# A change to a kernel

A Trainium2 kernel in raw Bass. Each change is traced through the code before it is run; then its result is given, and at the end why.

## The inputs

From the reference program:

~~~python
kernel_name = 'mk_xattn_seq_d2_seqx_r4_7123b8'
~~~

The reference program's inputs, by name, type and shape:

~~~text
x: float32 [8, 112, 512]
ctx_2048: float32 [8, 375, 512]
mask_Bx1xSxS2_ff0: float32 [8, 1, 112, 375]
L0_xattn_Wq: float32 [512, 512]
L0_xattn_bq: float32 [512]
L0_xattn_Wk: float32 [512, 128]
L0_xattn_bk: float32 [128]
L0_xattn_Wv: float32 [512, 128]
L0_xattn_bv: float32 [128]
L0_xattn_Wo: float32 [512, 512]
L0_xattn_bo: float32 [512]
L0_xattn_gamma: float32 [512]
L0_xattn_beta: float32 [512]
L1_xattn_ln1_scale: float32 [512]
L1_xattn_ln1_offset: float32 [512]
L1_xattn_wq1: float32 [512, 2048]
L1_xattn_bq1: float32 [2048]
L1_xattn_wk1: float32 [512, 2048]
L1_xattn_bk1: float32 [2048]
L1_xattn_wv1: float32 [512, 2048]
L1_xattn_bv1: float32 [2048]
L1_xattn_wo1: float32 [2048, 512]
L1_xattn_bo1: float32 [512]
L1_xattn_bias_k1: float32 [1, 1, 16, 128]
L1_xattn_bias_v1: float32 [1, 1, 16, 128]
L1_xattn_ln2_scale: float32 [512]
L1_xattn_ln2_offset: float32 [512]
L1_xattn_wq2: float32 [512, 2048]
L1_xattn_bq2: float32 [2048]
L1_xattn_wk2: float32 [512, 2048]
L1_xattn_bk2: float32 [2048]
L1_xattn_wv2: float32 [512, 2048]
L1_xattn_bv2: float32 [2048]
L1_xattn_wo2: float32 [2048, 512]
L1_xattn_bo2: float32 [512]
L1_xattn_bias_k2: float32 [1, 1, 16, 128]
L1_xattn_bias_v2: float32 [1, 1, 16, 128]
L1_xattn_ln_mlp_scale: float32 [512]
L1_xattn_ln_mlp_offset: float32 [512]
L1_xattn_w_fc1: float32 [512, 2048]
L1_xattn_b_fc1: float32 [2048]
L1_xattn_w_fc2: float32 [2048, 512]
L1_xattn_b_fc2: float32 [512]
~~~

## The kernel

This version passes the check below. Parts that the changes do not touch are left out, as marked.

~~~python
from contextlib import ExitStack
import concourse.bass as bass
from concourse import mybir
F32 = mybir.dt.float32
F32R = mybir.dt.float32r
ALU = mybir.AluOpType
ACT = mybir.ActivationFunctionType
AX_X = mybir.AxisListType.X
P = 128
B, L, S, D = 8, 112, 375, 512
HALVES = 2
HB = B // HALVES
T = HB * L
DC = D // P
SC = 3
KC = S // SC
SK = S + 1
NH0, HD0 = 32, 16
C0 = 4
HPC = NH0 // C0
KV2 = 2
ATT = 2
NH1, HD1 = 16, 128
G1 = 4
HPG = NH1 // G1
GW = HPG * HD1
NG = ATT * G1
MLPG = 4
# ... lines 29 to 32 left out
PJ, SCR, TP = 3, 2, 2
# ... lines 34 to 71 left out
def group_units(a, g):
# ... lines 73 to 79 left out
    for c in range(DC):
        names.append(("r", HB - 1, c))
        if g == G1 - 1 and c % 2 == 1:
            names.append(("x", NORMED_LAST[c // 2]))
    return names + [("v", 1, h) for h in range(HPG)] + [("o", 2), ("o", 3)]
PRE = [places(pre_units(half)) for half in range(HALVES)]
PRE_MID = [places(pre_mids(half)) for half in range(HALVES)]
# ... lines 87 to 93 stand in the diff
PJ_AT, MID_AT = [], []
pj_at, mid_at = 0, 0
for half in range(HALVES):
    at, mid = {"pre": pj_at}, {"pre": mid_at}
    at["l0"], mid["l0"] = at["pre"] + padded(len(PRE[half])), mid["pre"] + len(PRE[half])
    at["w0"], mid["w0"] = at["l0"], mid["l0"]
    pj_at, mid_at = at["w0"] + padded(HB), mid["w0"]
# ... lines 101 to 110 left out
    MID_AT.append(mid)
NT, NQUAD = C0 * HB * HPC, C0 * HB * HPC // 4
SC_A, SC_GU = NT, HB * HPG
SC_H = SC_A + NG * SC_GU
AUX = []
for n in range(NT):
    AUX += [L0_AT[n]] if n in L0_AT else []
# ... lines 118 to 129 stand in the diff
WB_H, WK_H = B_M + MLPG // 2, K_M + MLPG // 2
FREE_K = WK_H - 1
WO_H = 1 + NG + MLPG
# ... lines 133 to 136 left out
RAW_X = RAW_Q + DC
RAW_W0 = RAW_X + DC
RAW_A = RAW_W0 + DC
RAW_GU = 4 * DC
# ... lines 141 to 154 left out
AT_ON = HB * S
AT_OT = AT_ON + P + 1
NAT = 2 * SC * D
NQ = NAT // DC
RH = DC * HPG * L2
V0 = 1 + 2 * HD0
VB = SC * 8 * V0
def xattn_program(nc, x, x_t, ctx_t, mask, wq0, wk0, wv0, wo0, wq, wk, wv, wo, w1, w2,
# ... lines 163 to 166 left out
    q_dram = nc.dram_tensor("queries0_scratch", (HALVES, C0, HPC, 2, 2, HD0, T), F32, kind="Internal").ap()
    rows8_dram = nc.dram_tensor("bias_rows_scratch", (2, NG, GW), F32, kind="Internal").ap()
    nat_dram = nc.dram_tensor("nat_scratch", (B, P, NAT), F32, kind="Internal").ap()
    with ExitStack() as ctx:
        def sb(name, shape, dt=F32):
            return ctx.enter_context(nc.sbuf_tensor(name, shape, dt))
        def sem(name):
            return ctx.enter_context(nc.semaphore(name))
# ... lines 175 to 179 left out
        qo = sb("qo", [P, 2 * HPG, T], F32R)
# ... lines 181 to 197 left out
        ln_cur, neg_max, inv_sum = few[:, 0:8], few[:, 8:16], few[:, 16:24]
# ... lines 199 to 208 left out
        o_t = xacc[0:V0, AT_OT:AT_OT + T]
        o_nat = xacc[:, AT_ON:AT_ON + P].rearrange("p (h d) -> p h d", d=HD0)
# ... lines 211 to 215 left out
        ot0 = [rr[:, i * C0 * T:(i + 1) * C0 * T].rearrange("p (c t) -> p c t", c=C0) for i in range(2)]
        at_pt0 = 2 * C0 * T
        pt0 = [[pt_hi[:], pt_lo[:]],
# ... lines 219 to 221 left out
        q0_split = [rr[:, at_q0 + e * T:at_q0 + (e + 1) * T] for e in range(2)]
        k0_split = [[f[:, 2 * D + e * SK:2 * D + (e + 1) * SK] for e in range(2)] for f in flat["k"]]
        v0 = [t.rearrange("p (s k d) -> p s k d", s=SC, k=8) for t in
              [nat[:, b * VB:(b + 1) * VB] for b in range(HB - 1)] + [k_lo[:].rearrange("p h n -> p (h n)")[:, 0:VB]]]
        wk0_parts = [f[:, 0:D] for f in flat["k"]]
# ... lines 227 to 241 stand in the diff
        raw_ready = [sem("raw_ready0"), sem("raw_ready1")]
        raw_free = [sem("raw_free0"), sem("raw_free1")]
        q_scaled = sem("q_scaled")
        split_hi, raw_scaled = sem("split_hi"), sem("raw_scaled")
        w_ready = {n: sem(f"w{n}_ready") for n in "bko"}
        w_free = {n: sem(f"w{n}_free") for n in "bko"}
        tok_ready, ctx_ready = sem("tok_ready"), sem("ctx_ready")
        ctx_hi_ready = sem("ctx_hi_ready")
        ctx_in = [sem(f"ctx_in{b}") for b in range(HB)]
        ctx_copied = sem("ctx_copied")
        nat_out = [sem("nat_out0"), sem("nat_out1")]
        nat_in = [sem(f"nat_in{c}") for c in range(DC)]
# ... lines 254 to 260 stand in the diff
            sem("ln_chain"), sem("std_ready"), sem("xn_ready"), sem("ln_t"), sem("ln_hi"), sem("ln_par"))
        moments_ready, ln_inv = sem("moments_ready"), sem("ln_inv")
        ln_lo = sem("ln_lo")
        post_ln, bias_added, stats_ready = sem("post_ln"), sem("bias_added"), sem("stats_ready")
        post_inv = sem("post_inv")
        mask_in, bo_in, rows_ready, out_done = sem("mask_in"), sem("bo_in"), sem("rows_ready"), sem("out_done")
        x_in = [sem(f"x_in{b}") for b in range(HB)]
        setup_dma, setup_dve, setup_pool, setup_bv, bx_out = (
            sem("setup_dma"), sem("setup_dve"), sem("setup_pool"), sem("setup_bv"), sem("bx_out"))
        pool_passed, dve_passed, pe_passed, sp_passed, act_passed = (
            sem("pool_passed"), sem("dve_passed"), sem("pe_passed"), sem("sp_passed"), sem("act_passed"))
        first_ctx = [t[:, 0:DC * S].rearrange("p (c n) -> p c n", c=DC) for t in (xacc, probs_flat)]
        came = [[first_ctx[b % 2] for b in range(HB)], [ctx_lo[:, :, b, 0:S].bitcast(F32) for b in range(HB)]]
        rows8 = [t[:].rearrange("p h n -> p (h n)")[0:NG, i * GW:(i + 1) * GW].bitcast(F32)
                 for t, i in ((pt_hi, 0), (pt_hi, 1))]
        row8 = xacc[0:NG, 1536 + SK:1536 + SK + P]
        block = ctx.enter_context(nc.Block())
        @block.sync
        def _(sp):
            sp.dma_start(prm, prm_in).then_inc(setup_dma, 16)
            sp.dma_start(rows8_dram[0], bias_v).then_inc(rows8_in, 16)
            sp.dma_start(rows8_dram[1], bv).then_inc(rows8_in, 16)
            for c in range(C0):
                at = PRM_C + 4 + 3 * ((c - 1) % C0)
                bias0 = prm_in[0:KV2 * 2 * HD0, at:at + 1].rearrange("(k e d) n -> k e d n", k=KV2, e=2)[:, 0, :, :]
# ... lines 286 to 293 left out
            def load_rows(n, w, rows, cols):
                for c in range(DC):
                    load(n + c, w[rows + c * P:rows + (c + 1) * P, cols:cols + GW], (1, GW))
            for hf in range(HALVES):
# ... lines 298 to 302 left out
                def load_q(ag):
                    load_rows(base + RAW_A + ag * RAW_GU + DC, wq, ag // G1 * D, ag % G1 * GW)
# ... lines 305 to 311 left out
                def load_keys0(c, b):
                    if c == 0:
                        sp.wait_ge(k0_out[b % 2], (hf * 2 + b // 2 + 1) * 64)
                    else:
                        sp.wait_ge(sc_ready, hf * SC_H + (c - 1) * HB * HPC + (b + 1) * HPC)
                    sp.sem_inc(sp_passed, 1)
                    sp.dma_start(k_hi[:, b, :].bitcast(F32),
                                 k_dram[hf, b, 2 * c:2 * c + 2].rearrange("g r e d n -> (g r e d) n")).then_inc(k0_in[b], 16)
                def store_queries0(c, split, n):
                    sp.wait_ge(split, n)
# ... lines 322 to 338 stand in the diff
                    return at["pre"] + pre[name] + 1
# ... lines 340 to 342 left out
                load_rows(base, wk0, 0, 0)
                for i in range(2):
                    load(base + RAW_V + i, wv0[2 * i * P:(2 * i + 2) * P, :].rearrange("(c p) n -> p c n", p=P), (2, P))
                if hf == 0:
                    sp.wait_ge(rows8_in, 32)
                    sp.sem_inc(sp_passed, 1)
# ... lines 349 to 358 left out
                for c in range(DC):
                    load(base + RAW_X + c, x_t[c * P:(c + 1) * P, hf * T:(hf + 1) * T], (1, T))
# ... lines 361 to 363 left out
                if hf == 0:
                    store_nat(0, 1, pre_freed("n", 1, SC - 1))
                    store_keys0(1, *pre_split("k", 1))
# ... lines 367 to 374 stand in the diff
                    sp.wait_ge(setup_bv, 3 * HPG)
                    for r, f in enumerate((flat["o"][0], flat["o"][1], flat["o"][0])):
                        sp.dma_start(bx_dram[:, r, :], f[0:NG, :].bitcast(F32)).then_inc(bx_out, 16)
                    store_nat(0, 3, pre_freed("n", 3, SC - 1))
# ... lines 379 to 412 stand in the diff
                        for r, part in enumerate((pt_hi, pt_hi, pt_lo)):
                            sp.dma_start(ex[r * HPG:(r + 1) * HPG, cols].bitcast(F32),
                                         part[KC:KC + 1, :, (SC - 1) * L:SC * L].bitcast(F32)).then_inc(ex_in, 16)
# ... lines 416 to 419 left out
                    sp.sem_inc(sp_passed, 1)
# ... lines 421 to 448 left out
        def _(pool):
# ... lines 450 to 457 left out
            for s in raw_free:
                pool.sem_inc(s, 1)
            def split_free(n, shape, hi, lo, signal, k, done, keep=False, scaled=None):
# ... lines 461 to 465 left out
                pool.sem_inc(pool_passed, 1)
                if scaled is not None:
                    nc.gpsimd.tensor_scalar(src, src, SCALE1, 0.0, ALU.mult, ALU.add).then_inc(q_scaled, 1)
                    pool.wait_ge(q_scaled, scaled)
                nc.gpsimd.tensor_scalar(hi, src, 1.0, 0.0, ALU.mult, ALU.add).then_inc(split_hi, 1)
                pool.wait_ge(split_hi, n + 1)
                nc.gpsimd.tensor_tensor(lo, src, hi.bitcast(F32), ALU.subtract).then_inc(signal, k)
# ... lines 473 to 481 stand in the diff
                for c in range(DC):
                    slot = (n + c) % 2
                    src = raw[:, slot, :].rearrange("p (c r k e d) -> p c r k e d", c=C0, r=2, k=KV2, e=2)[:, :, 0, :, 0, :]
                    hi, lo = (f[:, c * P:(c + 1) * P].rearrange("p (c k d) -> p c k d", c=C0, k=KV2) for f in wk0_parts)
                    pool.wait_ge(raw_ready[slot], ((n + c) // 2 + 1) * 16)
                    nc.gpsimd.tensor_scalar(src, src, SCALE0, 0.0, ALU.mult, ALU.add).then_inc(raw_scaled, 1)
                    pool.wait_ge(raw_scaled, scaled + c + 1)
                    nc.gpsimd.tensor_scalar(hi, src, 1.0, 0.0, ALU.mult, ALU.add).then_inc(split_hi, 1)
                    pool.wait_ge(split_hi, n + c + 1)
                    nc.gpsimd.tensor_tensor(lo, src, hi.bitcast(F32), ALU.subtract).then_inc(w_ready["k"], 1)
                    pool.wait_ge(w_ready["k"], use * DC + c + 1)
                    pool.sem_inc(raw_free[slot], 1)
            def values0(n, use):
                for i in range(2):
                    hi, lo = (f[:, 2 * P * i:2 * P * (i + 1)].rearrange("p (c n) -> p c n", n=P) for f in wv0_parts)
                    split_free(n + i, (2, P), hi, lo, w_ready["k"], 2, use * DC + 2 * (i + 1))
            for hf in range(HALVES):
                base = hf * RAW_H
                use_b, use_k, free_k = hf * WB_H, hf * WK_H, hf * FREE_K
                pool.wait_ge(w_free["k"], free_k + 1)
# ... lines 502 to 506 left out
                for c in range(DC):
                    split_free(base + RAW_X + c, (1, T), h_hi[:, c, :], h_lo[:, c, :], tok_ready, 1, hf * DC + c + 1)
                    if hf == 0 and c == 0:
                        nc.gpsimd.memset(bx[:].bitcast(F32), 0.0)
# ... lines 511 to 524 stand in the diff
                    nc.gpsimd.tensor_tensor(xa[0:L, b, :], xa[0:L, b, :], tmp[0][0:L, :], ALU.add).then_inc(bias_added, 1)
                pool.wait_ge(bias_added, hf * 16 + HB)
                nl = hf * NL
                for b in range(HB):
# ... lines 529 to 531 left out
                    nc.gpsimd.tensor_scalar(tmp[0][0:L, :], xa[0:L, b, :], mean_var[0:L, b, 0:1],
                                            rstd[0:L, b:b + 1], ALU.subtract, ALU.mult).then_inc(xn_ready, 1)
                pool.wait_ge(post_ln, (hf + 1) * 2 * HB)
                for s in raw_free:
                    pool.sem_inc(s, 1)
# ... lines 537 to 543 left out
                for m in range(MLPG):
                    mb = base + RAW_M + m * 2 * DC
                    slot, use = w1_use(hf, m)
# ... lines 547 to 549 left out
        def _(pe):
# ... lines 551 to 555 left out
            def transpose(dst, src, parts):
                return nc.tensor.transpose(dst, src, ident[0:parts, 0:parts])
            def natural(half, b, base, k=1):
                pe.wait_ge(ctx_in[b], half * 16 + 16)
                for s in range(SC):
                    pe.wait_ge(pj_free, base + s + 1)
                    for c in range(DC):
                        last = transpose(pj[(base + s) % PJ][0:KC, c * P:(c + 1) * P],
# ... lines 564 to 593 left out
            for hf in range(HALVES):
                at, pre = PJ_AT[hf], PRE[hf]
                pjb = at["pre"]
                def keys0(b, bank, ready, free, n, chunks=range(DC)):
                    if chunks[0] == 0:
                        if hf == 0:
                            pe.wait_ge(ctx_ready, b + 1)
                        pe.wait_ge(free, n)
                        if b == 0:
                            pe.wait_ge(w_ready["k"], hf * WK_H * DC + DC)
                    for c in chunks:
                        last = three(bank[:, 0:SK], [f[:, c * P:(c + 1) * P] for f in wk0_parts],
                                     (ctx_hi[:, c, b, :], ctx_lo[:, c, b, :]), c == 0, c == DC - 1)
                    if chunks[-1] == DC - 1:
                        last.then_inc(ready, 1)
                def queries0(k, bank, ready, free, n, chunks=range(DC)):
                    if chunks[0] == 0:
                        pe.wait_ge(free, n)
                    for c in chunks:
                        if k == 0:
                            pe.wait_ge(w_ready["b"], hf * WB_H * DC + c + 1)
                            pe.wait_ge(tok_ready, hf * DC + c + 1)
                            pe.sem_inc(pe_passed, 1)
                        last = three(bank[:, 0:T], [w["b"][:, c, k * P:(k + 1) * P] for w in (w_hi, w_lo)],
                                     (h_hi[:, c, :], h_lo[:, c, :]), c == 0, c == DC - 1)
                    if chunks[-1] == DC - 1:
                        last.then_inc(ready, 1)
                def values_t(b):
# ... lines 622 to 627 left out
                    for c in range(DC):
                        last = three(pj[unit % PJ][:, 0:SK], [f[:, c * P:(c + 1) * P] for f in wv0_parts],
                                     (ctx_hi[:, c, b, :], ctx_lo[:, c, b, :]), c == 0, c == DC - 1)
                    last.then_inc(pj_ready, 1)
                def values(b):
# ... lines 633 to 636 left out
                    for s in range(SC):
                        last = transpose(pj[unit % PJ][0:KC, s * P:(s + 1) * P],
                                         vt[:, s * KC:(s + 1) * KC], P)
                    last.then_inc(pj_ready, 1 if b < HB - 1 else 1 + padded(len(pre)) - len(pre))
# ... lines 641 to 644 left out
                for name in pre_units(hf):
# ... lines 646 to 648 left out
                    elif name[0] == "k":
                        keys0(name[1], bank, pj_ready, pj_free, pjb + pre[name] + 1)
                    elif name[0] == "q":
                        queries0(0, bank, pj_ready, pj_free, pjb + pre[name] + 1)
                    elif name[0] == "vt":
# ... lines 654 to 685 stand in the diff
                    if s < SC - 1:
                        nc.tensor.matmul(first_rows, v[:, 0:1 + HD0], p_lo, start=False, stop=False)
# ... lines 688 to 705 stand in the diff
                for n in range(NT):
                    transpose0(n)
# ... lines 708 to 720 stand in the diff
                        weigh0(n // 4 - 1, n % 4 - 1)
                    if n >= 16 and n % 8 == 0:
                        out_transpose0((n - 16) // 8)
                out_transpose0(NT // 8 - 2)
                weigh0(NQUAD - 1, 0)
                weigh0(NQUAD - 1, 1)
                four_transpose0(NQUAD - 2)
# ... lines 728 to 741 stand in the diff
                        unit = gu["k", b, h]
                        pe.wait_ge(pj_free, gpj + unit + 1)
                        for c in range(DC):
                            if b == 0 and h == 0:
                                pe.wait_ge(w_ready["k"], use_k * DC + c + 1)
                            last = three(pj[unit % PJ][:, 0:SK],
                                         [w["k"][:, c, h * P:(h + 1) * P] for w in (w_hi, w_lo)],
                                         (ctx_hi[:, c, b, :], ctx_lo[:, c, b, :]), c == 0, c == DC - 1)
                        last.then_inc(pj_ready, 1)
# ... lines 751 to 757 left out
                    def transpose1(b, h):
# ... lines 759 to 761 left out
                        for s in range(SC):
                            last = transpose(tp[n % TP][0:KC + 1, s * L:(s + 1) * L],
                                             probs[0:L, h, s * KC:(s + 1) * KC + 1], L)
                        last.then_inc(tp_ready, 1)
                    def weigh1(b, c):
# ... lines 767 to 771 left out
                        for s in range(SC):
                            last = three(pj[unit % PJ][:, 0:T],
# ... lines 774 to 869 left out
        def _(act):
            def move(dst, src, ready, n, bias=None, mid=None):
                act.wait_ge(ready, n)
                if bias is None:
                    i = nc.scalar.activation(dst, src, ACT.Copy)
                else:
                    i = nc.scalar.activation(dst, src, ACT.Identity, bias=bias)
                if mid is not None:
                    i.then_inc(mid, 1)
# ... lines 879 to 928 left out
            for hf in range(HALVES):
                at, mid, pre = PJ_AT[hf], MID_AT[hf], PRE[hf]
# ... lines 931 to 946 left out
                def keys0(b, bank, ready, n, mid):
                    if hf * 2 + b // 2 > 0:
                        act.wait_ge(k0_out[b % 2], (hf * 2 + b // 2) * 64)
                    move(k0_split[b % 2][0], bank[:, 0:SK], ready, n, bias=bk0, mid=mid)
                def queries0(c, bank, ready, n, mid):
                    if hf * C0 + c > 0:
                        act.wait_ge(q0_out, (hf * C0 + c) * 64)
                    bias = PRM_C + (0 if c == 0 else 3 * c)
                    move(q0_split[0], bank[:, 0:T], ready, n, bias=prm[:, bias:bias + 1], mid=mid)
                    if c == C0 - 1:
                        act.sem_inc(w_free["b"], 1)
                for name in PRE_MID[hf]:
# ... lines 959 to 961 left out
                    elif name[0] == "k":
                        keys0(name[1], bank, pj_ready, pjb + pre[name] + 1, pj_mid)
                    elif name[0] == "q":
                        queries0(0, bank, pj_ready, pjb + pre[name] + 1, pj_mid)
                    elif name[0] == "vt":
# ... lines 967 to 982 stand in the diff
                for n in range(NT):
                    if n == 4:
                        for t in nat_out:
                            act.wait_ge(t, (hf + 1) * HB // 2 * 16)
                        if hf == 0:
# ... lines 988 to 1003 stand in the diff
                        act.sem_inc(w_free["k"], 1)
                    if n >= 16 and n % 8 == 0:
                        out0((n - 16) // 8)
                    if n == NT - 16:
# ... lines 1008 to 1014 left out
                act.wait_ge(exp_ready, hf * SC_H + SC_A + SCR)
# ... lines 1016 to 1018 left out
                def load_nat(b, c):
                    cols = slice(c * NQ, (c + 1) * NQ)
                    act.dma_start(nat[:, cols].bitcast(F32), nat_dram[hf * HB + b, :, cols]).then_inc(nat_in[c], 16)
                def rows_of(layer):
                    act.dma_start(tmp[2][0:L, :],
                                  rows_in[0:1, (layer + 3) * D:(layer + 4) * D].partition_broadcast(L)).then_inc(rows_ready, 16)
                def attend(a, g):
# ... lines 1026 to 1032 stand in the diff
                        move(k_hi[:, h, 0:S], pj[unit % PJ][:, 0:S], pj_ready, gpj + unit + 1,
                             bias=cur[:, 4 + h:5 + h], mid=pj_mid)
                        if b == HB - 1 and h == HPG - 1:
                            act.sem_inc(w_free["k"], 1)
# ... lines 1037 to 1161 left out
        def _(dve):
            def lo_of(dst, src, hi, mid, n, signal, k=1, bias=None):
                dve.wait_ge(mid, n)
                if bias is None:
                    i = nc.vector.tensor_tensor(dst, src, hi.bitcast(F32), ALU.subtract)
                else:
                    i = nc.vector.scalar_tensor_tensor(dst, src, bias, hi.bitcast(F32), ALU.add, ALU.subtract)
                i.then_inc(signal, k)
# ... lines 1170 to 1185 left out
            def scaled(nl, b, unit, pad=1):
# ... lines 1187 to 1218 left out
            def natural(half, b, base, mid0, k=1):
                for s in range(SC):
                    hi, lo = (stage_parts[b % 2][0:KC, :, e, s, :] for e in range(2))
                    lo_of(lo, pj[(base + s) % PJ][0:KC, :].rearrange("p (c n) -> p c n", c=DC), hi, pj_mid,
                          mid0 + s + 1, pj_free, k if s == SC - 1 else 1)
            def split_ctx(half, b, seen):
                if half == 1:
                    dve.wait_ge(pj_ready, seen)
                lo_of(ctx_lo[:, :, b, 0:S], came[half][b], ctx_hi[:, :, b, 0:S],
                      ctx_hi_ready, half * HB + b + 1, ctx_ready)
            nc.vector.memset(stage[0][96:P, :].bitcast(F32), 0.0)
            dve.wait_ge(setup_pool, 2)
            dve.sem_inc(pj_free, PJ)
# ... lines 1232 to 1238 stand in the diff
            nc.vector.tensor_scalar(bk0, bk0, SCALE0, None, ALU.mult).then_inc(setup_dve, 1)
            q1 = prm[:, 0:PRM_LN].rearrange("p (j e) -> p j e", e=16)[:, :, 0:HPG]
            nc.vector.tensor_scalar(q1, q1, SCALE1, None, ALU.mult).then_inc(setup_dve, 1)
            dve.wait_ge(setup_dve, 2)
            def extra_values():
                dve.wait_ge(setup_pool, 5)
                dve.wait_ge(rows8_in, 64)
                for h in range(HPG):
                    at, cols = h * GW + h * P, slice(h * P, (h + 1) * P)
                    if h > 0:
                        dve.wait_ge(setup_bv, 3 * h)
                    nc.vector.tensor_tensor(row8, rows8[0][:, cols], rows8[1][:, cols], ALU.subtract).then_inc(setup_bv, 1)
# ... lines 1251 to 1255 left out
            for hf in range(HALVES):
                at, mid, pre = PJ_AT[hf], MID_AT[hf], PRE[hf]
# ... lines 1258 to 1265 left out
                def keys0(b, bank, mid, n, free):
                    lo_of(k0_split[b % 2][1], bank[:, 0:SK], k0_split[b % 2][0], mid, n, free, bias=bk0)
                def queries0(c, bank, mid, n, free):
                    bias = PRM_C + (0 if c == 0 else 3 * c)
                    lo_of(q0_split[1], bank[:, 0:T], q0_split[0], mid, n, free, bias=prm[:, bias:bias + 1])
                def values_out(b):
                    hi, lo = (v0[b][0:KC, :, :, 1 + e * HD0:1 + (e + 1) * HD0] for e in range(2))
# ... lines 1273 to 1282 left out
                for name in pre_units(hf):
# ... lines 1284 to 1288 left out
                    elif name[0] == "q":
                        queries0(0, bank, pj_mid, midb + PRE_MID[hf][name] + 1, pj_free)
                    elif name[0] == "vt":
                        values_t_out(name[1])
                    elif name[0] == "v":
                        if hf == 0 and name[1] == 0:
                            empty_rows()
# ... lines 1296 to 1302 stand in the diff
                        probs[0:L, n % 4, 0:S], scores[n % SCR][0:L, 0:S], mask_v[:, n // HPC % HB, :], -1.0, 3.0e38,
# ... lines 1304 to 1325 stand in the diff
                    max0(n)
# ... lines 1327 to 1348 stand in the diff
                    dve.wait_ge(cur_ready, hf * CUR_H + ag + 1)
                    kb = cur[:, 8:12].unsqueeze(2)
                    nc.vector.tensor_copy(k_hi[:, :, S:SK], kb).then_inc(kbias_hi, 1)
                    dve.wait_ge(kbias_hi, hf * NG + ag + 1)
# ... lines 1353 to 1355 left out
                def attend(a, g):
                    ag = hf * NG + a * G1 + g
                    gpj, gmid = at["g", a, g], mid["g", a, g]
                    gu, gm = GU[a][g], GM[a][g]
                    nl = hf * NL + a
# ... lines 1361 to 1367 stand in the diff
                        lo_of(k_lo[:, h, 0:S], pj[gu[name] % PJ][:, 0:S], k_hi[:, h, 0:S], pj_mid,
                              gmid + gm[name] + 1, pj_free, bias=cur[:, 4 + h:5 + h])
                    def queries1(h):
                        name = ("q", h)
                        lo_of(qo_lo[:, h, :], pj[gu[name] % PJ][:, 0:T], qo_hi[:, h, :], pj_mid,
                              gmid + gm[name] + 1, pj_free, bias=cur[:, h:h + 1])
                    def max1(b, h):
                        n = b * HPG + h
                        dve.wait_ge(sc_ready, gsc + n + 1)
# ... lines 1377 to 1391 left out
                    def weigh1(b, c):
                        name, cols = ("r", b, c), slice(b % 2 * L, b % 2 * L + L)
# ... lines 1394 to 1396 left out
                    def values1(two, h):
                        name, cols = ("v", two, h), slice(two * L2, (two + 1) * L2)
# ... lines 1399 to 1517 left out
                    def keys1(h):
                        name = ("k", 0, h)
                        lo_of(k_lo[:, h, 0:S], pj[gu[name] % PJ][:, 0:S], k_hi[:, h, 0:S], pj_mid,
                              mid["g", 0, 0] + GM[0][0][name] + 1, pj_free, bias=cur[:, 4 + h:5 + h])
# ... lines 1522 to 1628 left out
~~~

## The check

Each version is built for the chip and then run in the instruction-level simulator with its race detector on. The run must end, and the outputs must be finite and agree with the reference within bounds. A version can fail by a data race, a semaphore race, a deadlock, NaN or inf, wrong values, a read of memory that it has not written, or a refusal by the build. The simulator fills memory that was never written with NaN and refuses most reads of bytes that still belong to an earlier tile. The race detector takes semaphore waits and drains, with what follows from them, as order. Queue order serves between TensorE's matmuls and transposes, except in the row-tile case below; on another engine it does not order a compute instruction's write after an earlier compute instruction's read, whatever the distance. It also counts as data races, when nothing orders them, two engines on one PSUM bank and 32-partition quadrant, reads included; two matmuls from different row tiles of one tiling mode into one bank and quadrant; and two Pool instructions in which different Q7 cores both read or both write the same 16 partitions, the cores being counted from each operand's start partition. A wait on an engine's compute instruction covers its earlier compute instructions. Most reads of SBUF or PSUM bytes last written under another tensor's name are refused, padding included.

## Change 1, to the kernel above

~~~diff
--- before.py
+++ after.py
@@ -87,7 +87,7 @@
 GU = [[places(group_units(a, g)) for g in range(G1)] for a in range(ATT)]
 GM = [[places([n for n in group_units(a, g) if n[0] not in "ox"]) for g in range(G1)] for a in range(ATT)]
 MID_GU = len(GM[0][0])
-L0_AT = {1: ("k", 2), 9: ("k", 3), 15: ("q", 1), 47: ("q", 2), 79: ("q", 3)}
+L0_AT = {1: ("k", 2), 5: ("k", 3), 12: ("q", 1), 44: ("q", 2), 76: ("q", 3)}
 MLP_U = [HPG + HB + SC, HPG + HB]
 MLP_O = [HPG + SC, HPG]
 MLP_PAD = [padded(n) - n for n in MLP_U]
@@ -118,12 +118,10 @@
     AUX += [("four", (n - 10) // 4)] if n >= 10 and n % 4 == 2 else []
     AUX += [("batch", (n - 16) // 8)] if n >= 16 and n % 8 == 0 else []
 AUX += [("batch", NT // 8 - 2), ("four", NQUAD - 2), ("four", NQUAD - 1), ("batch", NT // 8 - 1)]
-NAUX = 2
 AUX_UNIT = places(AUX)
 AUX_MID = places([name for name in AUX if name[0] != "four"])
 AUX_H, AUX_MID_H = len(AUX), len(AUX_MID)
-TP_A = TM_A = NT
-TP_H = TM_H = NT + NG * SC_GU
+TP_H = TM_H = NG * SC_GU
 O_H = NQUAD
 B_G, K_G = 1, 2
 B_M, K_M = B_G + 2 * NG, K_G + NG
@@ -227,15 +225,19 @@
         wv0_parts = [f[:, D:2 * D] for f in flat["k"]]
         stage = [rr[:, i * NAT:(i + 1) * NAT] for i in range(2)]
         stage_parts = [t.rearrange("p (c e s n) -> p c e s n", c=DC, e=2, s=SC) for t in stage]
-        pj = [ctx.enter_context(nc.psum_tensor(f"pj{i}", [P, 512], F32)) for i in range(PJ)]
+        pj_two = ctx.enter_context(nc.psum_tensor("pj_two", [P, 2, 512], F32))
+        pj2 = ctx.enter_context(nc.psum_tensor("pj2", [P, 512], F32))
+        pj = [pj_two[:, 0, :], pj_two[:, 1, :], pj2[:, :]]
         scores = [ctx.enter_context(nc.psum_tensor(f"scores{i}", [P, 512], F32)) for i in range(SCR)]
-        tp = [ctx.enter_context(nc.psum_tensor(f"tp{i}", [P, 512], F32)) for i in range(TP)]
+        tp_two = ctx.enter_context(nc.psum_tensor("tp_two", [P, 2, 512], F32))
+        tp = [tp_two[:, i, :] for i in range(TP)]
         o_ps = ctx.enter_context(nc.psum_tensor("o_ps", [P, 512], F32))
-        o_banks, aux = (o_ps, pj[PJ - 1]), pj[0:NAUX]
+        twos, aux = (tp_two, pj_two), pj2
         pj_ready, pj_mid, pj_free = sem("pj_ready"), sem("pj_mid"), sem("pj_free")
         sc_ready = sem("sc_ready")
         tp_ready, tp_mid, tp_free = sem("tp_ready"), sem("tp_mid"), sem("tp_free")
         o_ready, o_mid = sem("o_ready"), sem("o_mid")
+        two_ready, two_mid, two_free = sem("two_ready"), sem("two_mid"), sem("two_free")
         aux_ready, aux_mid, aux_free = sem("aux_ready"), sem("aux_mid"), sem("aux_free")
         max_ready, exp_ready = sem("max_ready"), sem("exp_ready")
         inv_ready, norm_ready = sem("inv_ready"), sem("norm_ready")
@@ -254,7 +256,7 @@
         ex_in, bx_in, rows8_in = sem("ex_in"), sem("bx_in"), sem("rows8_in")
         cur_ready, kbias_hi = sem("cur_ready"), sem("kbias_hi")
         k0_out, q0_out = [sem("k0_out0"), sem("k0_out1")], sem("q0_out")
-        k0_in, q0_in = [sem(f"k0_in{b}") for b in range(HB)], [sem(f"q0_in{kv}") for kv in range(KV2)]
+        k0_in, q0_in = [sem(f"k0_in{b}") for b in range(HB)], [sem(f"q0_in{b}") for b in range(HB)]
         o_inv, o_nat_ready = sem("o_inv"), sem("o_nat_ready")
         qh_done = sem("qh_done")
         ln_chain, std_ready, xn_ready, ln_t, ln_hi, ln_par = (
@@ -322,17 +324,20 @@
                     for r in range(2):
                         for e in range(2):
                             sp.dma_start(q_dram[hf, c, :, r, e, :, :], q0_split[e].bitcast(F32)).then_inc(q0_out, 16)
-                def load_queries0(c, kv):
-                    sp.wait_ge(q0_out, (hf * C0 + c + 1) * 64)
+                def load_queries0(c, b):
+                    if b == 0:
+                        sp.wait_ge(q0_out, (hf * C0 + c + 1) * 64)
                     if c > 0:
-                        sp.wait_ge(sc_ready, hf * SC_H + c * HB * HPC - 4 * (KV2 - 1 - kv))
-                    sp.sem_inc(sp_passed, 1)
-                    sp.dma_start(qo[64 * kv:64 * kv + 64, 4 * kv:4 * kv + 4, :].bitcast(F32),
-                                 q_dram[hf, c, 4 * kv:4 * kv + 4].rearrange("j r e d t -> (r e d) j t")).then_inc(q0_in[kv], 16)
+                        sp.wait_ge(sc_ready, hf * SC_H + (c - 1) * HB * HPC + (b + 1) * HPC)
+                    cols = slice(b * L, (b + 1) * L)
+                    for kv in range(KV2):
+                        sp.dma_start(qo[64 * kv:64 * kv + 64, 4 * kv:4 * kv + 4, cols].bitcast(F32),
+                                     q_dram[hf, c, 4 * kv:4 * kv + 4, :, :, :, cols].rearrange("j r e d t -> (r e d) j t")
+                                     ).then_inc(q0_in[b], 16)
                 def pre_split(*name):
                     return pj_free, at["pre"] + pre[name] + 1 + PJ
                 def aux_split(*name):
-                    return aux_free, hf * AUX_H + AUX_UNIT[name] + 1 + NAUX
+                    return aux_free, hf * AUX_H + AUX_UNIT[name] + 1
                 def load_row(n, w, c):
                     load(n + c, w[c * P:(c + 1) * P, 0:GW], (1, GW))
                 def pre_freed(*name):
@@ -367,8 +372,8 @@
                     load_keys0(0, 0)
                     load_keys0(0, 1)
                     store_queries0(0, *pre_split("q", 0))
-                    load_queries0(0, 0)
-                    load_queries0(0, 1)
+                    for b in range(HB):
+                        load_queries0(0, b)
                     sp.wait_ge(pj_free, pre_freed("n", 2, SC - 1) + PJ)
                     load_mask()
                     store_nat(0, 2, pre_freed("n", 2, SC - 1))
@@ -379,34 +384,30 @@
                 else:
                     store_queries0(0, *pre_split("q", 0))
                     load_keys0(0, 0)
-                    load_queries0(0, 0)
-                    load_queries0(0, 1)
+                    for b in range(HB):
+                        load_queries0(0, b)
                     store_keys0(1, *pre_split("k", 1))
                     load_keys0(0, 1)
                 for b in (2, 3):
                     store_keys0(b, *aux_split("k", b))
                     load_keys0(0, b)
-                    load_keys0(1, b - 2)
                 for c in range(1, C0):
                     store_queries0(c, *aux_split("q", c))
-                    load_keys0(c, 2)
-                    load_queries0(c, 0)
-                    load_keys0(c, 3)
-                    load_queries0(c, 1)
+                    for b in range(HB):
+                        load_keys0(c, b)
+                        load_queries0(c, b)
+                        if c == 3 and b == 1:
+                            load_q(0)
                     if c == 1:
+                        load_rows(base + RAW_W0, wo0, 0, 0)
                         if hf == 0:
                             sp.dma_start(ctx_dram, ctx_t[:, HB:B, :]).then_inc(ctx_copied, 16)
-                        load_rows(base + RAW_W0, wo0, 0, 0)
                     elif c == 2:
                         load_k(0)
-                    if c + 1 < C0:
-                        load_keys0(c + 1, 0)
-                        load_keys0(c + 1, 1)
-                load_q(0)
                 for ag in range(NG):
                     a, g = divmod(ag, G1)
                     gpj, unit = at["g", a, g], GU[a][g]
-                    gtp = hf * TP_H + TP_A + ag * SC_GU
+                    gtp = hf * TP_H + ag * SC_GU
                     def store_extra(b):
                         sp.wait_ge(tp_free, gtp + b * HPG + HPG + TP)
                         cols = slice(b % 2 * L, b % 2 * L + L)
@@ -473,9 +474,16 @@
                 pool.wait_ge(signal, done)
                 if not keep:
                     pool.sem_inc(raw_free[slot], 1)
-            def weights(n, name, free, use, keep=0, scaled=None):
-                pool.wait_ge(w_free[name], free + 1)
-                for c in range(DC):
+            def scale_outputs(hf, i):
+                pool.wait_ge(o_inv, hf * O_H + 2 * i + 2)
+                pool.wait_ge(aux_free, hf * AUX_H + AUX_UNIT["four", 2 * i + 1] + 1)
+                nc.gpsimd.tensor_tensor(o_nat[0:L], o_nat[0:L],
+                                        inv_sum[0:L, :].unsqueeze(2).broadcast_to([L, HPC, HD0]),
+                                        ALU.mult).then_inc(o_nat_ready, 1)
+            def weights(n, name, free, use, keep=0, scaled=None, chunks=range(DC)):
+                if chunks[0] == 0:
+                    pool.wait_ge(w_free[name], free + 1)
+                for c in chunks:
                     split_free(n + c, (1, GW), w_hi[name][:, c, :], w_lo[name][:, c, :], w_ready[name], 1,
                                use * DC + c + 1, c >= DC - keep, None if scaled is None else scaled + c + 1)
             def keys0(n, use, scaled):
@@ -511,14 +519,19 @@
                         nc.gpsimd.memset(ex[:].bitcast(F32), 0.0)
                         for f in flat["o"]:
                             nc.gpsimd.memset(f[0:NG, :].bitcast(F32), 0.0).then_inc(setup_pool, 1)
-                weights(base + RAW_W0, "o", hf * WO_H, hf * WO_H)
-                def queries1(ag, keep=0):
+                def queries1(ag, keep=0, chunks=range(DC)):
                     weights(base + RAW_A + ag * RAW_GU + DC, "b", use_b + B_G + 2 * ag, use_b + B_G + 2 * ag, keep,
-                            (hf * NG + ag) * DC)
-                def keys1(ag):
-                    weights(base + RAW_A + ag * RAW_GU, "k", free_k + 1 + ag, use_k + K_G + ag)
-                keys1(0)
-                queries1(0, keep=2)
+                            (hf * NG + ag) * DC, chunks=chunks)
+                def keys1(ag, chunks=range(DC)):
+                    weights(base + RAW_A + ag * RAW_GU, "k", free_k + 1 + ag, use_k + K_G + ag, chunks=chunks)
+                for i in range(NT // 8):
+                    scale_outputs(hf, i)
+                    if i in (3, 4):
+                        weights(base + RAW_W0, "o", hf * WO_H, hf * WO_H, chunks=range(2 * i - 6, 2 * i - 4))
+                    if i in (7, 8):
+                        keys1(0, range(2 * i - 14, 2 * i - 12))
+                    if i in (9, 10):
+                        queries1(0, keep=2, chunks=range(2 * i - 18, 2 * i - 16))
                 pool.wait_ge(bo_in, hf * 16 + 16)
                 for b in range(HB):
                     pool.wait_ge(x_in[b], hf * 16 + 16)
@@ -654,32 +667,34 @@
                         values_t(name[1])
                     elif name[0] == "v":
                         values(name[1])
-                sc0, tp0, o0, aux0 = hf * SC_H, hf * TP_H, hf * O_H, hf * AUX_H
+                sc0, two0, o0, aux0 = hf * SC_H, hf * NT // 2, hf * O_H, hf * AUX_H
                 def scores0(n):
                     c, b, j = n // (HB * HPC), n // HPC % HB, n % HPC
                     if n % HPC == 0:
                         pe.wait_ge(k0_in[b], (hf * C0 + c + 1) * 16)
-                    if b == 0 and j % 4 == 0:
-                        pe.wait_ge(q0_in[j // 4], (hf * C0 + c + 1) * 16)
+                        pe.wait_ge(q0_in[b], (hf * C0 + c + 1) * 32)
                     pe.wait_ge(max_ready, sc0 + n + 1)
                     nc.tensor.matmul(scores[n % SCR][0:L, 0:SK], qo[:, j, b * L:(b + 1) * L],
                                      k_hi[:, b, :], start=True, stop=True).then_inc(sc_ready, 1)
                 def transpose0(n):
+                    two, i = divmod(n, 2)
                     pe.wait_ge(exp_ready, sc0 + n + 1 + SCR)
-                    pe.wait_ge(tp_free, tp0 + n + 1)
+                    if i == 0 and two >= 2:
+                        pe.wait_ge(two_free, two0 + two - 1)
                     for s in range(SC):
-                        last = transpose(tp[n % TP][0:KC, s * L:(s + 1) * L],
+                        last = transpose(twos[two % 2][0:KC, i, s * L:(s + 1) * L],
                                          probs[0:L, n % 4, s * KC:(s + 1) * KC], L)
-                    last.then_inc(tp_ready, 1)
+                    if i == 1:
+                        last.then_inc(two_ready, 1)
                 def weigh0(u, s):
                     c, b, kv = u // (2 * HB), u // 2 % HB, u % 2
                     if s == 0:
-                        pe.wait_ge(tp_free, tp0 + 4 * u + 4 + TP)
-                        if u > 1:
-                            pe.wait_ge(o_mid, o0 + u - 1)
+                        pe.wait_ge(two_free, two0 + 2 * u + 2)
+                        if u > 0:
+                            pe.wait_ge(o_mid, o0 + u)
                     v = v0[b][0:KC, s, 2 * c + kv, :]
                     p_hi, p_lo = (t[0:KC, :, s * L:(s + 1) * L] for t in pt0[u % 2])
-                    all_rows, first_rows = (o_banks[u % 2][0:m, 0:T] for m in (V0, 1 + HD0))
+                    all_rows, first_rows = (o_ps[0:m, 0:T] for m in (V0, 1 + HD0))
                     if s == SC - 1:
                         nc.tensor.matmul(first_rows, v[:, 0:1 + HD0], p_lo, start=False, stop=False)
                     last = nc.tensor.matmul(all_rows, v, p_hi, start=(s == 0), stop=(s == SC - 1))
@@ -688,18 +703,15 @@
                     if s == SC - 1:
                         last.then_inc(o_ready, 1)
                 def four_transpose0(u):
-                    unit = AUX_UNIT["four", u]
                     pe.wait_ge(o_mid, o0 + u + 1)
-                    pe.wait_ge(aux_free, aux0 + unit + 1)
+                    pe.wait_ge(aux_free, aux0 + AUX_UNIT["four", u])
                     for h in range(4):
-                        last = transpose(aux[unit % NAUX][0:L, V0 * h:V0 * h + V0], o_t[:, h * L:(h + 1) * L], V0)
+                        last = transpose(aux[0:L, V0 * h:V0 * h + V0], o_t[:, h * L:(h + 1) * L], V0)
                     last.then_inc(aux_ready, 1)
                 def out_transpose0(i):
-                    unit = AUX_UNIT["batch", i]
                     pe.wait_ge(o_nat_ready, hf * C0 * HB + i + 1)
-                    pe.wait_ge(aux_free, aux0 + unit + 1)
-                    transpose(aux[unit % NAUX][:, 0:L],
-                              o_nat[0:L, :, :].rearrange("p h d -> p (h d)"), L).then_inc(aux_ready, 1)
+                    pe.wait_ge(aux_free, aux0 + AUX_UNIT["batch", i])
+                    transpose(aux[:, 0:L], o_nat[0:L, :, :].rearrange("p h d -> p (h d)"), L).then_inc(aux_ready, 1)
                 pe.wait_ge(pj_free, at["l0"] + PJ)
                 for n in range(4):
                     scores0(n)
@@ -708,13 +720,10 @@
                     if n + 4 < NT:
                         scores0(n + 4)
                     for step, name in L0_AT.items():
-                        unit = AUX_UNIT[name]
-                        place = name[1], aux[unit % NAUX], aux_ready, aux_free, aux0 + unit + 1
-                        if name[0] == "k" and n in (step - 1, step):
+                        if n in (step - 1, step):
                             i = 2 * (n - step + 1)
-                            keys0(*place, (i, i + 1))
-                        if name[0] == "q" and step - 4 < n <= step:
-                            queries0(*place, (n - step + 3,))
+                            make = keys0 if name[0] == "k" else queries0
+                            make(name[1], aux, aux_ready, aux_free, aux0 + AUX_UNIT[name], (i, i + 1))
                     if n >= 10 and n % 4 == 2:
                         four_transpose0((n - 10) // 4)
                     if n >= 5 and n % 4 >= 1:
@@ -728,14 +737,15 @@
                 weigh0(NQUAD - 1, 2)
                 four_transpose0(NQUAD - 1)
                 out_transpose0(NT // 8 - 1)
-                pe.wait_ge(aux_free, aux0 + AUX_H + NAUX)
+                pe.wait_ge(aux_free, aux0 + AUX_H)
+                pe.wait_ge(two_free, two0 + NT // 2)
                 for b in range(HB):
                     out_part(at["w0"], hf * WO_H, b, b, ot0, pad=3 if b == HB - 1 else 1)
                 def attend(a, g):
                     ag = hf * NG + a * G1 + g
                     gpj, gu = at["g", a, g], GU[a][g]
                     gsc = hf * SC_H + SC_A + (a * G1 + g) * SC_GU
-                    gtp = hf * TP_H + TP_A + (a * G1 + g) * SC_GU
+                    gtp = hf * TP_H + (a * G1 + g) * SC_GU
                     use_q = hf * WB_H + B_G + 2 * (a * G1 + g)
                     use_k, use_o = hf * WK_H + K_G + a * G1 + g, hf * WO_H + 1 + a * G1 + g
                     def keys1(b, h):
@@ -967,16 +977,16 @@
                         values_t(name[1])
                     elif name[0] == "v":
                         values(name[1])
-                sc0, tp0, o0, aux0 = hf * SC_H, hf * TP_H, hf * O_H, hf * AUX_H
+                sc0, two0, o0, aux0 = hf * SC_H, hf * NT // 2, hf * O_H, hf * AUX_H
                 def exps0(n):
                     act.wait_ge(max_ready, sc0 + n + 1 + SCR)
                     nc.scalar.activation(probs[0:L, n % 4, 0:S], probs[0:L, n % 4, 0:S], ACT.Exp,
                                          bias=neg_max[0:L, n % HPC:n % HPC + 1], scale=-1.0).then_inc(exp_ready, 1)
                 def outputs(u):
-                    move(o_t, o_banks[u % 2][0:V0, 0:T], o_ready, o0 + u + 1, mid=o_mid)
+                    move(o_t, o_ps[0:V0, 0:T], o_ready, o0 + u + 1, mid=o_mid)
                 def out0(i):
                     unit, (c, b) = AUX_UNIT["batch", i], divmod(i, HB)
-                    move(ot0[0][:, c, b * L:(b + 1) * L], aux[unit % NAUX][:, 0:L], aux_ready, aux0 + unit + 1,
+                    move(ot0[0][:, c, b * L:(b + 1) * L], aux[:, 0:L], aux_ready, aux0 + unit + 1,
                          bias=prm[:, PRM_C + 2 + 3 * c:PRM_C + 3 + 3 * c], mid=aux_mid)
                 for n in range(3):
                     exps0(n)
@@ -988,16 +998,18 @@
                             act.wait_ge(bx_out, 48)
                             act.sem_inc(w_free["o"], 1)
                         act.sem_inc(act_passed, 1)
-                    move(pt0[n // 4 % 2][0][0:KC, n % 4, :], tp[n % TP][0:KC, 0:SC * L], tp_ready,
-                         tp0 + n + 1, mid=tp_mid)
+                    if n >= 8 and n % 4 == 0:
+                        outputs((n - 8) // 4)
+                    if n % 2 == 1:
+                        two = n // 2
+                        move(pt0[n // 4 % 2][0][0:KC, n % 4 - 1:n % 4 + 1, :], twos[two % 2][0:KC, :, 0:SC * L],
+                             two_ready, two0 + two + 1, mid=two_mid)
                     if n + 3 < NT:
                         exps0(n + 3)
-                    if n >= 8 and n % 4 == 0:
-                        outputs((n - 8) // 4)
                     if n in L0_AT:
                         name, unit = L0_AT[n], AUX_UNIT[L0_AT[n]]
                         make = keys0 if name[0] == "k" else queries0
-                        make(name[1], aux[unit % NAUX], aux_ready, aux0 + unit + 1, aux_mid)
+                        make(name[1], aux, aux_ready, aux0 + unit + 1, aux_mid)
                     if n == 20:
                         for t in k0_out:
                             act.wait_ge(t, (hf + 1) * 2 * 64)
@@ -1026,7 +1038,7 @@
                     ag = hf * NG + a * G1 + g
                     gpj, gmid, gu = at["g", a, g], mid["g", a, g], GU[a][g]
                     gsc = hf * SC_H + SC_A + (a * G1 + g) * SC_GU
-                    gtp = hf * TP_H + TP_A + (a * G1 + g) * SC_GU
+                    gtp = hf * TP_H + (a * G1 + g) * SC_GU
                     nl = hf * NL + a
                     def keys1(b, h):
                         unit = gu["k", b, h]
@@ -1232,7 +1244,6 @@
             dve.sem_inc(max_ready, SCR)
             dve.sem_inc(exp_ready, SCR)
             dve.sem_inc(tp_free, TP)
-            dve.sem_inc(aux_free, NAUX)
             dve.sem_inc(ex_in, 16)
             nc.vector.memset(stage[1][96:P, :].bitcast(F32), 0.0)
             dve.wait_ge(setup_dma, 80)
@@ -1296,7 +1307,7 @@
                         if hf == 0 and name[1] == 2:
                             extra_values()
                         values_out(name[1])
-                sc0, tm0, aux0, am0 = hf * SC_H, hf * TM_H, hf * AUX_H, hf * AUX_MID_H
+                sc0, two0, aux0, am0 = hf * SC_H, hf * NT // 2, hf * AUX_H, hf * AUX_MID_H
                 def max0(n):
                     dve.wait_ge(sc_ready, sc0 + n + 1)
                     nc.vector.tensor_tensor_reduce(
@@ -1304,22 +1315,16 @@
                         ALU.add, ALU.min, neg_max[0:L, n % HPC:n % HPC + 1]).then_inc(max_ready, 1)
                 def sum_outputs(u):
                     unit, at_h = AUX_UNIT["four", u], 4 * (u % 2)
-                    four = aux[unit % NAUX][0:L, 0:4 * V0].rearrange("p (h x) -> p h x", x=V0)
+                    four = aux[0:L, 0:4 * V0].rearrange("p (h x) -> p h x", x=V0)
                     dve.wait_ge(aux_ready, aux0 + unit + 1)
                     nc.vector.reciprocal(inv_sum[0:L, at_h:at_h + 4], four[:, :, 0]).then_inc(o_inv, 1)
                     nc.vector.tensor_reduce(o_nat[0:L, at_h:at_h + 4, :],
                                             four[:, :, 1:V0].rearrange("p h (e d) -> p h d e", e=2),
                                             AX_X, ALU.add).then_inc(aux_free, 1)
-                def scale_outputs(i):
-                    dve.wait_ge(o_inv, hf * O_H + 2 * i + 2)
-                    dve.wait_ge(aux_free, aux0 + AUX_UNIT["four", 2 * i + 1] + 1 + NAUX)
-                    nc.vector.tensor_tensor(o_nat[0:L], o_nat[0:L],
-                                            inv_sum[0:L, :].unsqueeze(2).broadcast_to([L, HPC, HD0]),
-                                            ALU.mult).then_inc(o_nat_ready, 1)
                 def out0(i):
                     name, (c, b) = ("batch", i), divmod(i, HB)
                     hi, lo = (o[:, c, b * L:(b + 1) * L] for o in ot0)
-                    lo_of(lo, aux[AUX_UNIT[name] % NAUX][:, 0:L], hi, aux_mid, am0 + AUX_MID[name] + 1, aux_free,
+                    lo_of(lo, aux[:, 0:L], hi, aux_mid, am0 + AUX_MID[name] + 1, aux_free,
                           bias=prm[:, PRM_C + 2 + 3 * c:PRM_C + 3 + 3 * c])
                 dve.wait_ge(mask_in, hf * 16 + 16)
                 for n in range(4):
@@ -1327,22 +1332,21 @@
                 for n in range(NT):
                     if n + 4 < NT:
                         max0(n + 4)
-                    lo_of(pt0[n // 4 % 2][1][0:KC, n % 4, :], tp[n % TP][0:KC, 0:SC * L],
-                          pt0[n // 4 % 2][0][0:KC, n % 4, :], tp_mid, tm0 + n + 1, tp_free)
+                    if n % 2 == 1:
+                        two = n // 2
+                        hi, lo = (p[0:KC, n % 4 - 1:n % 4 + 1, :] for p in pt0[n // 4 % 2])
+                        lo_of(lo, twos[two % 2][0:KC, :, 0:SC * L], hi, two_mid, two0 + two + 1, two_free)
                     if n in L0_AT:
                         name = L0_AT[n]
                         make = keys0 if name[0] == "k" else queries0
-                        make(name[1], aux[AUX_UNIT[name] % NAUX], aux_mid, am0 + AUX_MID[name] + 1, aux_free)
+                        make(name[1], aux, aux_mid, am0 + AUX_MID[name] + 1, aux_free)
                     if n >= 10 and n % 4 == 2:
                         sum_outputs((n - 10) // 4)
-                        if n % 8 == 6:
-                            scale_outputs((n - 14) // 8)
                     if n >= 16 and n % 8 == 0:
                         out0((n - 16) // 8)
                 out0(NT // 8 - 2)
                 sum_outputs(NQUAD - 2)
                 sum_outputs(NQUAD - 1)
-                scale_outputs(NT // 8 - 1)
                 out0(NT // 8 - 1)
                 def group_operands(ag):
                     nc.vector.tensor_copy(cur[:], prm[:, ag * 16:(ag + 1) * 16]).then_inc(cur_ready, 1)
@@ -1361,7 +1365,7 @@
                     rows = hf * 64 + (a + 2) * 16
                     st = hf * ST_H + 2 * HB + (a * G1 + g) * HB
                     gsc = hf * SC_H + SC_A + (a * G1 + g) * SC_GU
-                    gtm = hf * TM_H + TM_A + (a * G1 + g) * SC_GU
+                    gtm = hf * TM_H + (a * G1 + g) * SC_GU
                     gg = ag * SC_GU
                     def keys1(b, h):
                         name = ("k", b, h)
~~~

### Trace

1. The diff in order:
   - `L0_AT` moves k3 to 5 and q1..q3 to 12, 44, 76.
   - `NAUX`, `TP_A` and `TM_A` go, and `TP_H` counts only the attend tiles.
   - PSUM becomes `pj_two`, `pj2`, two `scores`, `tp_two`, `o_ps`. New semaphores are `two_ready/mid/free`, and `aux` is `pj2` alone.
   - `q0_in` goes per batch b. `load_queries0` takes b and issues two DMAs.
   - SP reorders its loads: W0, `load_k(0)`, and `load_q(0)` inside c=3.
   - Pool takes `scale_outputs` from DVE and interleaves W0, k and q weights in chunks.
   - PE, ACT and DVE work on pairs of transposes. `outputs` moves earlier on ACT. The initial `aux_free` credit goes.

2. PSUM space. 2+1+2+2+1 = 8 banks of 2 KiB, exactly the eight the Trainium skill gives. `pj_two` and `tp_two` have 512 fp32 per row, so each `[:, i, :]` is one bank. Every single matmul or transpose stays in one bank. ACT and DVE read `[0:125, 2, 336]` over two banks, and the skill's page of advanced details says one instruction may read several PSUM banks. No refusal follows.

3. Pair ring. `transpose0(n)` writes `twos[two % 2]`, with the wait `two_free >= two0 + two - 1` for two >= 2.
   - n=4: two=2 needs 1, so pair 0 has been read by DVE.
   - n=64: two=32 needs 31, so pair 30 is done.
   - n=126: two=63 needs 62.

   ACT waits `two_ready` (raised on the second tile's last transpose, covering the first) and DVE waits `two_mid`, so ACT and DVE are not in one bank together. In half 1, two0=64, and PE already waited `two_free, two0 + NT // 2`.

4. Who owned these banks before? `pj_two` and `pj2` are covered by `pe.wait_ge(pj_free, at["l0"] + PJ)`. For `tp_two` in half 1 the old `tp_free` wait is gone. Its last readers are attend's splits into `pt`, whose result attend's weighing must wait for, but lines 767 to 771 are left out. On the way out, the waits on `AUX_H` and `two0 + NT // 2` cover pj and tp.

5. Single aux bank. NT=128. The AUX order is k2(1), k3(5), four0(10), q1(12), four1(14), batch0(16), four2(18), and so on. PE starts a split unit at step-1: 0, 4, 11, 43, 75. Does another aux unit fall between the halves of an accumulation? Fours sit at n%4=2 and batches at n%8=0: 42 and 46 around 43/44, and 74 and 78 around 75/76; at 44 and 76 there is no batch. None intrudes. PE waits `aux_free >= aux0 + unit`, all earlier units freed, with the credit removed consistently: `aux_split` uses unit+1, the end uses AUX_H. DVE is the only incrementer shown.

6. `pt0` reuse. Quad u+2 rewrites `pt0[u % 2]` from n=4u+9. ACT at n=4u+8 first runs `outputs(u)`, waiting `o_ready` u+1, which covers all reads by `weigh0(u)`. This move ahead of the pair copy is what makes the rewrite safe. DVE's lo follows through `two_mid`. `weigh0(u,0)` at n=4u+5 waits `two_free` 2u+2, raised at DVE n=4u+3.

7. Does `outputs` moved ahead of `exps0(n+3)` close a cycle? ACT n=8 waits weigh0(0), which PE finishes at n=7. That needs exps 7 (ACT n=4), scores0(11) with max 9 (DVE n=5), and lo of pair 2 behind ACT n=5. All precede ACT n=8. `weigh0(1,0)` at PE n=9 waits `o_mid` 1, from ACT n=8. No cycle; the same offsets hold at u=30.

8. `o_t` and `o_ps`. `outputs(u+1)` overwrites `o_t` after `o_ready` u+2, raised at PE n=4u+11; `four_transpose0(u)` ran at 4u+10, so its reading is covered. At the tail, `four_transpose0(30)` precedes `weigh0(31, 2)`. `weigh0(31,0)` needs `outputs(30)`, which the loop (last u=29) does not issue; lines 1008 to 1014, unchanged, hold the tail.

9. Pool `scale_outputs`. Operands `o_nat` and `inv_sum` are SBUF views, so Pool may touch them. It waits `o_inv` 2i+2 and `aux_free` for four(2i+1), which the reduce raises. `sum_outputs(2i+2)` next overwrites `o_nat`, after the aux_ready of four(2i+2) at n=8i+18; PE did batch i at 8i+16 after `o_nat_ready`. Pool's reads and writes and PE's read are therefore ordered before it. The tail order batch14, four30, four31, batch15 keeps this.

10. Can Pool block on weights while PE needs the next scale? Raw slots number two, and SP blocks on them.
   - W0: SP reaches it after sc_ready 32 (PE n=27). Two chunks load; Pool takes them after scale 3 (four7, n=38), then the other two load for i=4. PE needs scale 4 at n=48.
   - k: SP gets there after sc_ready 64 (n=59), with slots freed at i=4. Chunks 0, 1 go at i=7 (four15, n=70), the next two at i=8 (n=78).
   - q: after `load_queries0(3,1)`, sc_ready 80 (n=75) and q3 at n=76. Slots are freed at i=8; chunks go at i=9 (n=86) and i=10.

   `w_free["b"]` comes at ACT n=76, `w_free["k"]` around n=20.

11. Does SP's stall starve PE? While SP waits in W0, PE is within c=1, fully loaded. In `load_k(0)`, PE works to n=70 with c=2 loaded until score 95. In `load_q(0)`, the stall lasts to n=86; PE needs c=3, b=0 at n=92 (already loaded) and b=2 at n=108. ACT n=76 waits `q0_out` 192, from store(2), issued after n=44. The deadlock suspicion closes.

12. Query loads. 64 partitions by 4 by 112 on both sides; (r e d) still has stride T after slicing. Two DMAs give 32, PE waits `(hf * C0 + c + 1) * 32`. The next c's pair waits `sc_ready` for (c-1,b), after PE's previous q0_in wait and after its reads, so increments cannot mix. The same rule protects `k_hi[:, b]`. Removing `sem_inc(sp_passed)` leaves the waits.

13. Other counts. `gtp`, `gtm` and `TP_H` drop the NT terms together, and the L0 loop no longer raises `tp_*`. `probs` slot n%4 is rewritten only after `sc_ready` of n+4, behind `transpose0(n)` on PE.

14. The riskiest new access is Pool's in-place scaling of `o_nat` between two DVE writers. It is closed by `pe.wait_ge(o_nat_ready, ...)` before a batch transpose that precedes the next four in the aux order. No fault was found on the printed lines; the remaining doubt is in left-out tails. The forecast is a pass.

Verdict before the run: it passes the check (chance of passing: 77 in 100).

### Result

The version passed the check. It also gave the right result on a Trainium2 chip.

## Why change 1 passed

A near version failed with a data race:

~~~text
PsumBankConflict: PSUM bank conflict (core 0): PE WRITE(pj2) and the earlier Activation READ(pj2) both use PSUM bank 2, partitions 0-31, and nothing orders them: the earlier instruction is Activation instruction #67 and engine PE is only synchronized with Activation instructions through #65.
Prior Instruction I-21655 : ACT Activation wait:S[aux_ready]>=6 out=[dt.float32r@rr_set:[[7168, 128], [1, 112]]] in=[dt.float32@pj2_set+264:[[512, 128], [1, 112]], dt.float32@prm_set+170:[[264, 128], [1, 1]], 1, 0] func=ActivationFunctionType.Identity  update:S[aux_mid]++1
[cut]
~~~

From that version to this one (the hunks that bear on the fault; 3 others are left out):

~~~diff
--- before.py
+++ after.py
@@ -122,9 +122,4 @@
 AUX_MID = places([name for name in AUX if name[0] != "four"])
 AUX_H, AUX_MID_H = len(AUX), len(AUX_MID)
-def aux_before(name):
-    i = AUX_UNIT[name]
-    same = [j for j in range(i) if name[0] in "kq" or AUX[j][0] in "kq"
-            or AUX[j][0] == name[0] and (AUX[j][1] - name[1]) % 2 == 0]
-    return same[-1] + 1 if same else 0
 TP_H = TM_H = NG * SC_GU
 O_H = NQUAD
@@ -282,9 +277,4 @@
                  for t, i in ((pt_hi, 0), (pt_hi, 1))]
         row8 = xacc[0:NG, 1536 + SK:1536 + SK + P]
-        def four_out(u):
-            return aux[0:L, 4 * V0 * (u % 2):4 * V0 * (u % 2 + 1)].rearrange("p (h x) -> p h x", x=V0)
-        def batch_out(i):
-            at = 8 * V0 + i % 2 * L
-            return aux[:, at:at + L]
         block = ctx.enter_context(nc.Block())
         @block.sync
@@ -715,12 +705,12 @@
                 def four_transpose0(u):
                     pe.wait_ge(o_mid, o0 + u + 1)
-                    pe.wait_ge(aux_free, aux0 + aux_before(("four", u)))
+                    pe.wait_ge(aux_free, aux0 + AUX_UNIT["four", u])
                     for h in range(4):
-                        last = transpose(four_out(u)[:, h, :], o_t[:, h * L:(h + 1) * L], V0)
+                        last = transpose(aux[0:L, V0 * h:V0 * h + V0], o_t[:, h * L:(h + 1) * L], V0)
                     last.then_inc(aux_ready, 1)
                 def out_transpose0(i):
                     pe.wait_ge(o_nat_ready, hf * C0 * HB + i + 1)
-                    pe.wait_ge(aux_free, aux0 + aux_before(("batch", i)))
-                    transpose(batch_out(i), o_nat[0:L, :, :].rearrange("p h d -> p (h d)"), L).then_inc(aux_ready, 1)
+                    pe.wait_ge(aux_free, aux0 + AUX_UNIT["batch", i])
+                    transpose(aux[:, 0:L], o_nat[0:L, :, :].rearrange("p h d -> p (h d)"), L).then_inc(aux_ready, 1)
                 pe.wait_ge(pj_free, at["l0"] + PJ)
                 for n in range(4):
@@ -997,5 +987,5 @@
                 def out0(i):
                     unit, (c, b) = AUX_UNIT["batch", i], divmod(i, HB)
-                    move(ot0[0][:, c, b * L:(b + 1) * L], batch_out(i), aux_ready, aux0 + unit + 1,
+                    move(ot0[0][:, c, b * L:(b + 1) * L], aux[:, 0:L], aux_ready, aux0 + unit + 1,
                          bias=prm[:, PRM_C + 2 + 3 * c:PRM_C + 3 + 3 * c], mid=aux_mid)
                 for n in range(3):
~~~

All the interleaved layer-0 units, key and query splits, fours and batches, now share one PSUM bank, `pj2`. The easiest break is PE writing the next unit while ACT still reads an earlier one. The code closes this with `pe.wait_ge(aux_free, aux0 + AUX_UNIT["four", u])`, and likewise for batches and splits. Every earlier unit must have been freed. For a batch, DVE's `lo_of` raises `aux_free` only after waiting on `aux_mid`, which ACT's read raises.

The near version gave fours and batches disjoint columns and used `aux_before`, which skips units of the other kind. Its message shows ACT waiting `aux_ready` >= 6 and reading `pj2` at 264. That is batch 0: unit 5, at `8 * V0` = 264 with V0 = 33. The PE write is likely `four_transpose0(2)`, next in order. There `aux_before(("four", 2))` is 4 (q1 is unit 3), so unit 5 was not awaited. Its other wait, `o_mid` three, reaches only `outputs(2)`, which ACT issues before that read; this fits "only synchronized with Activation instructions through #65".

The deciding rule comes from the message and the PSUM page of the Trainium skill: two engines on one bank and 32-partition quadrant collide even at disjoint columns. This version's full wait needs unit 6 to see six frees. The near version on a chip: not run.

The trace in hindsight. The forecast was right. Step 5 decided it: it listed the aux order and found each unit waiting until all earlier units are freed, though it did not call the danger a bank conflict, and step 14 named Pool's scaling as the riskiest access instead.

Step 7 is false in "and lo of pair 2 behind ACT n=5". `weigh0(0, 2)` at PE n=7 needs `two_free` 2, so only pairs 0 and 1, and on DVE `max0(9)` precedes that split at n=5. The no-cycle finding stands.

Step 6 is false in "This move ahead of the pair copy is what makes the rewrite safe". Pair copies run only at odd n, so `outputs(u)` at n=4u+8 would precede the copy at n=4u+9 from its old place in the iteration too.

Step 4 (attend's last reads of `tp_two`) and step 8 (where `outputs(30)` is issued) rested on left-out lines. The pass settles these for the check.

To carry over. When units from several engines are packed into one PSUM bank, check that each PE write waits for the release of every earlier unit in that bank and quadrant, because disjoint columns do not keep the engines apart.
